# A change to a kernel

A Trainium2 kernel in raw Bass. Each change is traced through the code before it is run; then its result is given, and at the end why.

## The inputs

From the reference program:

~~~python
kernel_name = 'mk_xattn_ffn_d1_seqx_r8_72af74'
~~~

The reference program's inputs, by name, type and shape:

~~~text
x: float32 [4, 512, 128]
ctx_1024: float32 [4, 77, 128]
L0_xattn_Wq: float32 [128, 128]
L0_xattn_Wk: float32 [128, 128]
L0_xattn_Wv: float32 [128, 128]
L0_xattn_gru_wih: float32 [384, 128]
L0_xattn_gru_whh: float32 [384, 128]
L0_xattn_gru_bih: float32 [384]
L0_xattn_gru_bhh: float32 [384]
L0_xattn_slot_norm_w: float32 [128]
L0_xattn_input_norm_w: float32 [128]
L0_ffn_Wg: float32 [128, 8]
L0_ffn_Wu: float32 [8, 128, 256]
L0_ffn_Wd: float32 [8, 256, 128]
L0_ffn_W1: float32 [128, 256]
L0_ffn_W2: float32 [256, 128]
~~~

## The kernel

This version passes the check below. Parts that the changes do not touch are left out, as marked.

~~~python
import concourse.bass as bass
from concourse import mybir
from contextlib import ExitStack
def slot_attention_moe_kernel(nc: bass.Bass, x, ctx_in, Wq, Wk, Wv, Wih, Whh, bih, bhh,
                              slot_w, input_w, Wg, Wu, Wd, W1, W2, out):
    fp32 = mybir.dt.float32
    f32r = mybir.dt.float32r
    ALU = mybir.AluOpType
    ACT = mybir.ActivationFunctionType
    AX = mybir.AxisListType
    B, S, D = x.shape
    M = ctx_in.shape[1]
    E, _, F = Wu.shape
    P = 128
    NT = S // P
    ROUNDS = 3
    STEPS = ROUNDS * B
    LAST = STEPS - B
    SCALE = float(D) ** -0.5
    RMS_EPS, SUM_EPS, LN_EPS = 1e-6, 1e-6, 1e-5
    FH = F // P
    NF = (E + 1) * FH
    NX = E * FH
    GATES = 3 * D
    NQ = 2 * NT
    WCOLS = 2 * NF * P
    WPART = WCOLS // LAST
    ROUTE = 9
    LAG = 4
    UPR, GR, HLR = 3, 3, 6
    VLOW = [0, 1, 3, 6, 9, 13, 16]
    GLOW = [f for f in range(NF) if f not in VLOW]
    ctx = ExitStack()
    with ctx:
        def sb(name, shape, dt=fp32):
            return ctx.enter_context(nc.sbuf_tensor(name, shape, dt))
        def sem(name):
            return ctx.enter_context(nc.semaphore(name))
        def sems(names):
            return [sem(n) for n in names.split()]
# ... lines 41 to 50 left out
        w_lo = sb("w_lo", [P, WCOLS], f32r)
        w_up = w_ffn[:, 0:NF * P].rearrange("p (n f) -> p n f", f=P)
        w_down = w_ffn[:, NF * P:WCOLS].rearrange("p (n d) -> p n d", d=D)
        ident = sb("ident", [P, P])
        ones = sb("ones", [P, 1])
# ... lines 56 to 59 left out
        earlier = sb("earlier", [P, E, E])
# ... lines 61 to 124 left out
        cw_hl = sb("cw_hl", [P, NT, 2, E], f32r)
        cw_row = sb("cw_row", [2 * E, B * S], f32r)
        g = work[:, 0:GR, :]
        gc = work[:, GR:2 * GR, :]
        y_t = work[:, 8, :]
        y_out = h_t[:].rearrange("p b (j d) -> p (b j) d", d=D)
        bank = [ctx.enter_context(nc.psum_tensor(f"bank{i}", [P, S], fp32)) for i in range(8)]
        SMALL, SCORE, RMSB, SUMB, RB, ZB, HNB, XNB = bank
        VALS = [bank[4], bank[5], bank[7], bank[4]]
        T, MID, Y = bank[1], bank[2], bank[7]
        UP = [bank[0], bank[3], bank[4]]
        CB = [bank[5], bank[6]]
# ... lines 137 to 163 left out
        h_turned, x1_ready, xn_hi_ready, xn_lo_ready, logits_done = sems(
            "h_turned x1_ready xn_hi_ready xn_lo_ready logits_done")
        route, gap_arg, gap_ready, cw_chain, cw_split, cw_turned, cwrow_ready = sems(
            "route gap_arg gap_ready cw_chain cw_split cw_turned cwrow_ready")
        up_done, cw_spread, gelu_done, scaled, g_hi_ready, v_lo_ready, g_lo_ready, down_done = sems(
            "up_done cw_spread gelu_done scaled g_hi_ready v_lo_ready g_lo_ready down_done")
# ... lines 170 to 174 left out
        def _(sp):
# ... lines 176 to 183 left out
            sp.dma_start(w_up[:, 0:FH, :], W1.rearrange("d (h f) -> d h f", f=P)).then_inc(in_ffn, 16)
            sp.dma_start(w_ffn[:, FH * P:NF * P].rearrange("d (e f) -> d e f", e=E),
                         Wu.rearrange("e d f -> d e f")).then_inc(in_ffn, 16)
            sp.dma_start(w_down[:, 0:FH, :], W2.rearrange("(h f) d -> f h d", f=P)).then_inc(in_ffn, 16)
            sp.dma_start(w_down[:, FH:NF, :], Wd.rearrange("e (h f) d -> f (e h) d", f=P)).then_inc(in_ffn, 16)
            sp.dma_start(wg_sb[:], Wg).then_inc(in_wg, 16)
            for c in range(B):
# ... lines 191 to 194 left out
        def _(pool):
# ... lines 196 to 206 left out
            def ln_pow(n, slot):
                pool.wait_ge(ln_var, n + 1)
                nc.gpsimd.tensor_tensor(ln_r[:, slot, :], var_e[:, slot, :], powers[:], ALU.pow).then_inc(ln_rstd, 1)
            def low_half(s, b):
                pool.wait_ge(hi_ready, s + 1)
                nc.gpsimd.tensor_tensor(in_lo[:, b * S:(b + 1) * S], h_t[:, b, :],
                                        in_hi[:, b * S:(b + 1) * S].bitcast(fp32), ALU.subtract).then_inc(lo_ready, 1)
            def body(k, b, lo):
                on = lambda first, last: lo is None or first <= lo <= last
                if on(-2, STEPS - 3):
                    pool.wait_ge(rms_arg, k + 3)
# ... lines 218 to 222 left out
                if on(1, LAST):
                    part = bass.ds((k - 1) * WPART, WPART)
                    nc.gpsimd.tensor_tensor(w_lo[:, part], w_ffn[:, part], w_hi[:, part].bitcast(fp32),
                                            ALU.subtract).then_inc(w_lo_ready, 1)
# ... lines 227 to 238 left out
            with pool.Fori(1, LAST - B + 2, B) as i:
                for j in range(B):
                    body(i + j, (1 + j) % B, None)
            for k in range(LAST + 1, STEPS - 1):
                body(k, k % B, k)
            ln_pow(B, 0)
            def difference(s):
                pool.wait_ge(n_act, s + 1)
                pool.wait_ge(zd_ready, s)
                b = s % B
                nc.gpsimd.tensor_tensor(diff[:], h_t[:, b, :], nn[:, b % 2, :], ALU.subtract).then_inc(diff_ready, 1)
            difference(STEPS - 2)
            def chunk(c, static):
                for f in GLOW:
                    if f == 8 and static == 0:
                        difference(STEPS - 1)
                    if f == 5 and static != B - 1:
                        ln_pow(B + c + 1, 0)
                    pool.wait_ge(g_hi_ready, NF * c + f + 1)
                    nc.gpsimd.tensor_tensor(g_lo[:, f % HLR, :], gc[:, f % GR, :], g_hi[:, f % HLR, :].bitcast(fp32),
                                            ALU.subtract).then_inc(g_lo_ready, 1)
            chunk(0, 0)
            with pool.Fori(1, B - 1) as c:
                chunk(c, None)
            chunk(B - 1, B - 1)
        @block.scalar
        def _(act):
# ... lines 266 to 272 left out
            act.wait_ge(ctx_turned, 1)
            nc.scalar.activation(ctx_t[:], bank[3][:, 0:B * M], ACT.Copy).then_inc(ctx_copied, 1)
            def first_slots(b):
                act.wait_ge(ln_turned, b + 1)
                nc.scalar.activation(h_t[:, b, :], bank[6 + b % 2][:], ACT.Copy).then_inc(ln_copied, 1)
            def square(s, b, lo):
                if lo is None or lo >= B:
                    act.wait_ge(h_ready, s - B + 1)
                else:
                    act.wait_ge(ln_copied, s + 1)
                nc.scalar.activation(sq[:, b % 2, :], h_t[:, b, :], ACT.Square).then_inc(sq_ready, 1)
            def high_half(b):
                nc.scalar.activation(in_hi[:, b * S:(b + 1) * S], h_t[:, b, :], ACT.Copy).then_inc(hi_ready, 1)
            def vals_high(b):
                act.wait_ge(vals_done, b + 1)
                nc.scalar.activation(vals_hi[0:M, b, :], VALS[b][0:M, 0:GATES], ACT.Copy,
                                     scale=ctx_rms[:, b:b + 1]).then_inc(vals_hi_ready, 1)
            def candidate(s, p):
                act.wait_ge(pre_ready, s + 1)
                nc.scalar.activation(nn[:, p, :], pre[:], ACT.Tanh, bias=cols[:, 2:3]).then_inc(n_act, 1)
            def body(k, b, lo, fill=lambda: None):
                on = lambda first, last: lo is None or first <= lo <= last
                if on(0, STEPS - 1):
                    act.wait_ge(attn_ready, k + 1)
                    nc.scalar.activation(attn_hi[0:M, b % 2, :], attn[:], ACT.Copy).then_inc(attn_hi_ready, 1)
                if on(-1, STEPS - 2):
                    p = (b + 1) % 2
# ... lines 300 to 317 left out
                    act.wait_ge(z_done, k + 1)
                    nc.scalar.activation(tz[:, b % 2, :], ZB[:], ACT.Tanh, scale=0.5, bias=half_b[:, 1:2]).then_inc(z_act, 1)
                if on(-2, STEPS - 3):
                    act.wait_ge(rms_spread, k + 3)
                    nc.scalar.activation(rms_b[:], RMSB[0:M, :], ACT.Copy).then_inc(rms_copied, 1)
                if on(0, STEPS - 4):
                    square(k + 3, (b + 3) % B, None if lo is None else lo + 3)
            def context_sums():
                act.wait_ge(in_ctx, 16)
                for b in range(B):
                    nc.scalar.activation(ctx_sq[:, b * D:(b + 1) * D], ctx_tok[:, b, :], ACT.Square,
                                         accum_out=ctx_ss[:, b:b + 1]).then_inc(ctx_squared, 1)
            def first_values():
                act.wait_ge(pads_zeroed, 1)
                vals_high(0)
                vals_high(1)
                vals_high(2)
                first_slots(2)
                square(2, 2, 2)
            act.wait_ge(keyw_done, 1)
            act.wait_ge(cols_copied, 1)
            nc.scalar.activation(key_w[:], bank[1][:, 0:D], ACT.Copy, scale=cols[:, 7:8]).then_inc(keyw_ready, 1)
            first_slots(0)
            square(0, 0, 0)
            body(-2, (-2) % B, -2, context_sums)
            act.wait_ge(gru_turned, 1)
            nc.scalar.activation(wih_t[:], bank[4][:, 0:GATES], ACT.Copy).then_inc(wih_ready, 1)
            first_slots(1)
            square(1, 1, 1)
            act.wait_ge(gru_turned, 2)
            nc.scalar.activation(whh_hi[:], bank[5][:, 0:GATES], ACT.Copy).then_inc(whh_hi_ready, 1)
            act.wait_ge(valw_done, 1)
            nc.scalar.activation(val_w[:], bank[3][:, 0:GATES], ACT.Copy, scale=cols[:, 7:8]).then_inc(valw_ready, 1)
            act.wait_ge(ctx_rstd, 1)
            body(-1, (-1) % B, -1, first_values)
            vals_high(3)
            act.wait_ge(pads_zeroed, 2)
            act.wait_ge(bias_ready, 1)
            body(0, 0, 0, lambda: first_slots(3))
            with act.Fori(1, LAST - B + 2, B) as i:
                for j in range(B):
                    body(i + j, (1 + j) % B, None)
            def expert_input(b):
                act.wait_ge(ln_turned, B + b + 1)
                nc.scalar.activation(xn_t[:], MID[:], ACT.Copy).then_inc(ln_copied, 1)
                nc.scalar.activation(in_hi[:, bass.ds(b * S, S)], MID[:], ACT.Copy).then_inc(xn_hi_ready, 1)
            def load_table():
                nc.scalar.activation(warm[:], ones[:], ACT.Gelu)
            for k in range(LAST + 1, STEPS - 2):
                body(k, k % B, k)
            body(STEPS - 2, (STEPS - 2) % B, STEPS - 2, load_table)
            body(STEPS - 1, (STEPS - 1) % B, STEPS - 1, lambda: expert_input(0))
            def gap(b):
                act.wait_ge(gap_arg, b + 1)
                nc.scalar.activation(tgap[:], arg[:], ACT.Tanh).then_inc(gap_ready, 1)
            def hidden_high(c, f, wrapped):
                if f >= FH:
                    act.wait_ge(scaled, NX * c + f - FH + 1)
                if f >= HLR or wrapped:
                    act.wait_ge(down_done, NF * c + f - HLR + 1)
                if f == 0 and not wrapped:
                    act.wait_ge(xn_done, STEPS)
                src = gc if f >= FH else g
                nc.scalar.activation(g_hi[:, f % HLR, :], src[:, f % GR, :], ACT.Copy).then_inc(g_hi_ready, 1)
            def copy_y(c):
                act.wait_ge(down_done, NF * (c + 1))
                nc.scalar.activation(y_t, Y[:], ACT.Copy).then_inc(y_copied, 1)
            def chunk(c, static):
                for f in range(NF):
                    if f == 2 and static == 0:
                        gap(0)
                    if f == 3 and static == 0:
                        candidate(STEPS - 1, (STEPS - 1) % 2)
                    if f == LAG and static != 0:
                        copy_y(c - 1)
                    if f == 9 and static != B - 1:
                        expert_input(c + 1)
                    if f == 15 and static != B - 1:
                        gap(c + 1)
                    if GR <= f < GR + FH:
                        act.wait_ge(v_lo_ready, len(VLOW) * c + f - GR + 1)
                    if f == 17 and static != B - 1:
                        act.wait_ge(cw_turned, c + 2)
                    act.wait_ge(up_done, NF * c + f + 1)
                    nc.scalar.activation(g[:, f % GR, :], UP[f % UPR][:], ACT.Gelu).then_inc(gelu_done, 1)
                    if f:
                        if f == 1 or f == 2:
                            act.wait_ge(gelu_done, NF * c + f)
                        hidden_high(c, f - 1, static != 0)
                    if f == 17 and static != B - 1:
                        nc.scalar.activation(cw_row[:, bass.ds((c + 1) * S, S)], MID[0:2 * E, :],
                                             ACT.Copy).then_inc(cwrow_ready, 1)
                hidden_high(c, NF - 1, static != 0)
            chunk(0, 0)
            with act.Fori(1, B - 1) as c:
                chunk(c, None)
            chunk(B - 1, B - 1)
            copy_y(B - 1)
        @block.vector
        def _(dve):
            nc.vector.memset(w_hi[:, 0:S].bitcast(fp32), 0.0).then_inc(idle_ready, 1)
            nc.vector.memset(ones[:], 1.0).then_inc(ones_ready, 1)
            nc.vector.memset(powers[:], -0.5).then_inc(powers_ready, 1)
            nc.vector.memset(fac[:, NT:NQ], 1.0).then_inc(fac_set, 1)
            dve.wait_ge(ident_ready, 1)
            nc.vector.tensor_tensor(sel_sum[:], ident[0:2 * NQ, 0:NQ], ident[0:2 * NQ, NQ:2 * NQ],
                                    ALU.add).then_inc(selsum_ready, 1)
            dve.wait_ge(selsum_ready, 1)
            nc.vector.tensor_copy(sel[:], sel_sum[:].unsqueeze(2).broadcast_to([2 * NQ, NQ, P])).then_inc(sel_ready, 1)
            def rows_at(b, j):
                return x_tok[:, bass.ds(b * NT + j, 1), :].rearrange("p o d -> p (o d)")
            def ln_spread(slot, b):
                for j in range(NT):
                    nc.vector.bn_stats(bn[:, slot, j, :], rows_at(b, j)).then_inc(ln_stats, 1)
            def ln_gather(slot):
                for j in range(NT):
                    nc.vector.bn_aggr(mv[:, slot, j, :], bn[:, slot, j, :]).then_inc(ln_mv, 1)
            def ln_args(n, slot):
                dve.wait_ge(ln_mv, NT * (n + 1))
                nc.vector.tensor_scalar(var_e[:, slot, :], mv[:, slot, :, 1], LN_EPS, None, ALU.add).then_inc(ln_var, 1)
            def ln_stat(n, slot, b):
                ln_spread(slot, b)
                dve.wait_ge(ln_stats, NT * (n + 1))
                ln_gather(slot)
                ln_args(n, slot)
            def normalise(n, slot, b, turned):
                dve.wait_ge(ln_rstd, n + 1)
                if turned is not None:
                    dve.wait_ge(ln_turned, turned)
                for j in range(NT):
                    last = nc.vector.tensor_scalar(xn_tok[:, slot, j, :], rows_at(b, j), mv[:, slot, j, 0:1],
                                                   ln_r[:, slot, j:j + 1], ALU.subtract, ALU.mult)
                last.then_inc(ln_scaled, 1)
            dve.wait_ge(in_x[0], 16)
            ln_stat(0, 0, 0)
            normalise(0, 0, 0, None)
            dve.wait_ge(cols_done, 1)
            nc.vector.tensor_copy(cols[:], bank[2][:, 0:8]).then_inc(cols_copied, 1)
            dve.wait_ge(in_x[1], 16)
            ln_stat(1, 1, 1)
            def split_keys():
                dve.wait_ge(keys_done, 1)
                nc.vector.tensor_scalar(keys[:], bank[5][:, 0:B * M], cols[:, 6:7], SCALE,
                                        ALU.mult, ALU.mult).then_inc(keys_copied, 1)
                dve.wait_ge(keys_copied, 1)
                nc.vector.tensor_copy(keys_hi[:], keys[:]).then_inc(keys_hi_ready, 1)
                dve.wait_ge(keys_hi_ready, 1)
                nc.vector.tensor_tensor(keys_lo[:], keys[:], keys_hi[:].bitcast(fp32), ALU.subtract).then_inc(keys_ready, 1)
            def vals_low(b):
                if b == 0:
                    dve.wait_ge(pads_zeroed, 3)
                dve.wait_ge(vals_hi_ready, b + 1)
                nc.vector.scalar_tensor_tensor(vals_lo[0:M, b, :], VALS[b][0:M, 0:GATES], ctx_rms[:, b:b + 1],
                                               vals_hi[0:M, b, :].bitcast(fp32), ALU.mult, ALU.subtract).then_inc(vals_ready, 1)
            def reset(s):
                dve.wait_ge(r_act, s + 1)
                dve.wait_ge(hn_act, s + 1)
                nc.vector.scalar_tensor_tensor(rn[:], tr[:], 1.0, hn[:], ALU.add, ALU.mult).then_inc(rn_ready, 1)
            def argument(s):
                dve.wait_ge(xn_done, s + 1)
                dve.wait_ge(rn_ready, s + 1)
                nc.vector.tensor_tensor(pre[:], rn[:], XNB[:], ALU.add).then_inc(pre_ready, 1)
            def difference(s, b):
                dve.wait_ge(n_act, s + 1)
                nc.vector.tensor_tensor(diff[:], h_t[:, b, :], nn[:, b % 2, :], ALU.subtract).then_inc(diff_ready, 1)
            def scaled_difference(s, b):
                dve.wait_ge(diff_ready, s + 1)
                nc.vector.scalar_tensor_tensor(zd[:], tz[:, b % 2, :], 1.0, diff[:], ALU.add, ALU.mult).then_inc(zd_ready, 1)
            def new_slots(s, b):
                dve.wait_ge(zd_ready, s + 1)
                nc.vector.scalar_tensor_tensor(h_t[:, b, :], zd[:], 0.5, nn[:, b % 2, :],
                                               ALU.mult, ALU.add).then_inc(h_ready, 1)
            def weights_low(s, p, first):
                dve.wait_ge(attn_hi_ready, s + 1)
                if first:
                    dve.wait_ge(pads_zeroed, 4)
                nc.vector.tensor_tensor(attn_lo[0:M, p, :], attn[:], attn_hi[0:M, p, :].bitcast(fp32),
                                        ALU.subtract).then_inc(attn_split, 1)
            def weights(s, p):
                nc.vector.scalar_tensor_tensor(attn[:], expo[:, p, :], rsum[:, p:p + 1], SUMB[0:M, :],
                                               ALU.mult, ALU.mult).then_inc(attn_ready, 1)
            def row_arguments():
                dve.wait_ge(ln_stats, NT * (B + 1))
                ln_gather(0)
                ln_args(B, 0)
            def body(k, b, lo, fills=()):
                on = lambda first, last: lo is None or first <= lo <= last
                fill = lambda i: fills[i]() if i < len(fills) and fills[i] else None
                if on(0, STEPS - 1):
                    dve.wait_ge(sum_spread, k + 1)
# ... lines 508 to 514 left out
                if on(-1, STEPS - 2):
                    p = (b + 1) % 2
                    bn_ = (b + 1) % B
                    nc.vector.tensor_tensor_reduce(out=score[:, p, :], in0=SCORE[0:M, :], in1=rms_b[:], scale=1.0,
                                                   scalar=-3.0e38, op0=ALU.mult, op1=ALU.max,
                                                   accum_out=smax[:, p:p + 1]).then_inc(score_ready, 1)
                    if lo == -1:
                        dve.wait_ge(ctx_rstd, 1)
                    dve.wait_ge(score_ready, k + 2)
                    nc.vector.tensor_scalar(nmax[:, p:p + 1], smax[:, p:p + 1], ctx_rms[:, bn_:bn_ + 1], -1.0,
                                            ALU.mult, ALU.mult).then_inc(nmax_ready, 1)
                if on(1, STEPS - 2):
                    reset(k - 1)
                fill(0)
                if on(-2, STEPS - 3):
                    dve.wait_ge(sq_summed, k + 3)
                    nc.vector.tensor_scalar(stat[:, 0:NT], SMALL[:, 0:NT], 1.0 / D, RMS_EPS,
                                            ALU.mult, ALU.add).then_inc(rms_arg, 1)
                if on(1, LAST):
                    if lo is None or lo == 1:
                        dve.wait_ge(in_ffn, 64)
                    part = bass.ds((k - 1) * WPART, WPART)
                    nc.vector.tensor_scalar(w_hi[:, part], w_ffn[:, part], 1.0, None, ALU.mult).then_inc(w_hi_ready, 1)
                if on(-1, STEPS - 2):
                    p = (b + 1) % 2
# ... lines 540 to 548 left out
                if on(-1, STEPS - 2):
                    dve.wait_ge(attn_summed, k + 2)
                    nc.vector.tensor_scalar(stat[:, NT:NQ], SMALL[:, NT:NQ], SUM_EPS, None, ALU.add).then_inc(sum_arg, 1)
                    dve.wait_ge(sum_arg, k + 2)
                    nc.vector.reciprocal(fac[:, NT:NQ], stat[:, NT:NQ]).then_inc(sum_ready, 1)
# ... lines 554 to 576 left out
                fill(2)
            body(-2, (-2) % B, -2, (None, split_keys))
            dve.wait_ge(ctx_squared, B)
            nc.vector.tensor_scalar(ctx_ms[:], ctx_ss[:], 1.0 / D, RMS_EPS, ALU.mult, ALU.add).then_inc(ctx_mean, 1)
            normalise(1, 1, 1, None)
            dve.wait_ge(in_x[2], 16)
            ln_stat(2, 0, 2)
            def second_norm():
                dve.wait_ge(whh_hi_ready, 1)
                nc.vector.tensor_tensor(whh_lo[:], bank[5][:, 0:GATES], whh_hi[:].bitcast(fp32),
                                        ALU.subtract).then_inc(whh_ready, 1)
                normalise(2, 0, 2, 1)
            def first_values():
                nc.vector.tensor_tensor(half_b[:, 0:2], cols[:, 0:2], cols[:, 3:5], ALU.add).then_inc(bias_sum, 1)
                nc.vector.tensor_copy(half_b[:, 2:3], cols[:, 5:6]).then_inc(bias_sum, 1)
                dve.wait_ge(in_x[3], 16)
                ln_spread(1, 3)
                vals_low(0)
                dve.wait_ge(bias_sum, 2)
                nc.vector.tensor_scalar(half_b[:], half_b[:], 0.5, None, ALU.mult).then_inc(bias_ready, 1)
            def last_norm():
                vals_low(3)
                normalise(3, 1, 3, 2)
            body(-1, (-1) % B, -1, (second_norm, first_values))
            dve.wait_ge(ln_stats, NT * B)
            ln_gather(1)
            vals_low(1)
            ln_args(3, 1)
            vals_low(2)
            body(0, 0, 0, (last_norm,))
            with dve.Fori(1, LAST - B + 2, B) as i:
                for j in range(B):
                    body(i + j, (1 + j) % B, None)
            def residual(b, turned=T):
                dve.wait_ge(h_turned, b + 1)
                nc.vector.tensor_tensor(x_tok[:, b * NT:(b + 1) * NT, :], x_tok[:, b * NT:(b + 1) * NT, :],
                                        turned[:].rearrange("p (j d) -> p j d", d=D), ALU.add).then_inc(x1_ready, 1)
            def input_low(b):
                dve.wait_ge(xn_hi_ready, b + 1)
                own = bass.ds(b * S, S)
                nc.vector.tensor_tensor(in_lo[:, own], xn_t[:], in_hi[:, own].bitcast(fp32),
                                        ALU.subtract).then_inc(xn_lo_ready, 1)
            def compare_logits(b):
                own = lg[:].unsqueeze(3).broadcast_to([P, NT, E, E])
                other = lg[:].unsqueeze(2).broadcast_to([P, NT, E, E])
                dve.wait_ge(logits_done, b + 1)
                nc.vector.tensor_copy(lg[:], T[:, 0:NT * E].rearrange("p (j e) -> p j e", e=E)).then_inc(route, 1)
                dve.wait_ge(route, ROUTE * b + 1)
                nc.vector.tensor_tensor(eq[:], other, own, ALU.is_equal).then_inc(route, 1)
                nc.vector.tensor_tensor(gt[:], other, own, ALU.is_gt).then_inc(route, 1)
            def break_ties(b):
                flat = lambda t: t[:].rearrange("p j e f -> p j (e f)")
                dve.wait_ge(route, ROUTE * b + 2)
                nc.vector.tensor_tensor(flat(tie), flat(eq), earlier[:].rearrange("p e f -> p (e f)").unsqueeze(1)
                                        .broadcast_to([P, NT, E * E]), ALU.mult).then_inc(route, 1)
                dve.wait_ge(route, ROUTE * b + 4)
                nc.vector.tensor_tensor(flat(ahead), flat(tie), flat(gt), ALU.add).then_inc(route, 1)
            def sum_of_two(b):
                dve.wait_ge(route, ROUTE * b + 5)
                nc.vector.reduce_sum(rank[:], ahead[:], AX.X).then_inc(route, 1)
                dve.wait_ge(route, ROUTE * b + 6)
                nc.vector.scalar_tensor_tensor(top[:], rank[:], 1.5, lg[:], ALU.is_lt, ALU.mult).then_inc(route, 1)
                nc.vector.tensor_scalar(half_top[:], rank[:], 1.5, 0.5, ALU.is_lt, ALU.mult).then_inc(route, 1)
                dve.wait_ge(route, ROUTE * b + 7)
                nc.vector.reduce_sum(pair[:], top[:], AX.X).then_inc(route, 1)
                dve.wait_ge(route, ROUTE * b + 9)
                nc.vector.scalar_tensor_tensor(arg[:], pair[:].unsqueeze(2).broadcast_to([P, NT, E]), -0.5, lg[:],
                                               ALU.mult, ALU.add).then_inc(gap_arg, 1)
            def weigh_experts(b, first):
                dve.wait_ge(gap_ready, b + 1)
                nc.vector.scalar_tensor_tensor(cw[:], tgap[:], 1.0, half_top[:], ALU.add, ALU.mult).then_inc(cw_chain, 1)
                dve.wait_ge(cw_chain, 2 * b + 1)
                if not first:
                    dve.wait_ge(cw_turned, b)
                nc.vector.tensor_copy(cw_hl[:, :, 0, :], cw[:]).then_inc(cw_chain, 1)
                dve.wait_ge(cw_chain, 2 * b + 2)
                nc.vector.tensor_tensor(cw_hl[:, :, 1, :], cw[:], cw_hl[:, :, 0, :].bitcast(fp32),
                                        ALU.subtract).then_inc(cw_split, 1)
            def weight_rows(b):
                dve.wait_ge(cw_turned, b + 1)
                nc.vector.tensor_scalar(cw_row[:, bass.ds(b * S, S)], MID[0:2 * E, :], 1.0, None,
                                        ALU.mult).then_inc(cwrow_ready, 1)
            def row_statistics():
                dve.wait_ge(x1_ready, 1)
                ln_spread(0, 0)
            for k in range(LAST + 1, STEPS - 2):
                body(k, k % B, k)
            body(STEPS - 2, (STEPS - 2) % B, STEPS - 2, (lambda: residual(0, MID), row_statistics))
            body(STEPS - 1, (STEPS - 1) % B, STEPS - 1, (lambda: normalise(B, 0, 0, 3),))
            input_low(0)
            scaled_difference(STEPS - 3, (STEPS - 3) % B)
            dve.wait_ge(mask_ready, 1)
            compare_logits(0)
            break_ties(0)
            sum_of_two(0)
            reset(STEPS - 1)
            weigh_experts(0, True)
            new_slots(STEPS - 3, (STEPS - 3) % B)
            weight_rows(0)
            argument(STEPS - 1)
            def store(c):
                dve.wait_ge(y_turned, c + 1)
                own = bass.ds(c * NT, NT)
                nc.vector.tensor_tensor(y_out[:, own, :], x_tok[:, own, :], T[:].rearrange("p (j d) -> p j d", d=D),
                                        ALU.add).then_inc(y_added, 1)
            def low_half(c, f):
                dve.wait_ge(g_hi_ready, NF * c + f + 1)
                src = gc if f >= FH else g
                nc.vector.tensor_tensor(g_lo[:, f % HLR, :], src[:, f % GR, :], g_hi[:, f % HLR, :].bitcast(fp32),
                                        ALU.subtract).then_inc(v_lo_ready, 1)
            def between(c, f, static):
                last, prepare = STEPS - 1, static != B - 1
                if static == 0:
                    if f == 2:
                        residual(1)
                    if f == 5:
                        scaled_difference(last - 1, (last - 1) % B)
                    if f == 8:
                        new_slots(last - 1, (last - 1) % B)
                    if f == 10:
                        scaled_difference(last, last % B)
                    if f == 14:
                        residual(2)
                    if f == 16:
                        new_slots(last, last % B)
                    if f == 17:
                        residual(3)
                elif f == 5:
                    store(c - 1)
                if not prepare:
                    return
                if f == 3 or (f == 0 and static != 0):
                    if static == 0:
                        dve.wait_ge(x1_ready, 2)
                        tiles = range(NT)
                    elif f == 0:
                        dve.wait_ge(x1_ready, B)
                        tiles = range(NT // 2)
                    else:
                        tiles = range(NT // 2, NT)
                    for j in tiles:
                        nc.vector.bn_stats(bn[:, 0, j, :], rows_at(c + 1, j)).then_inc(ln_stats, 1)
                if f == 4:
                    ln_gather(0)
                    ln_args(B + c + 1, 0)
                if f == 6:
                    normalise(B + c + 1, 0, c + 1, B + c + 1)
                if f == 9:
                    input_low(c + 1)
                if f == 11:
                    compare_logits(c + 1)
                if f == 12:
                    break_ties(c + 1)
                if f == 13:
# ... lines 731 to 733 left out
            def chunk(c, static):
                for f in range(NF):
                    if f >= FH:
                        e = (f - FH) // FH
                        if f == 4 and static != B - 1:
                            dve.wait_ge(ln_stats, NT * (B + c + 2))
                        if f % FH == 0:
                            dve.wait_ge(cw_spread, E * c + e + 1)
                        if f < FH + GR:
                            if static != 0:
                                prior = NF - GR + f % GR
                                if prior in VLOW:
                                    dve.wait_ge(v_lo_ready, len(VLOW) * (c - 1) + VLOW.index(prior) + 1)
                                else:
                                    dve.wait_ge(g_lo_ready, len(GLOW) * (c - 1) + GLOW.index(prior) + 1)
                        elif f - GR in VLOW:
                            dve.wait_ge(v_lo_ready, len(VLOW) * c + VLOW.index(f - GR) + 1)
                        else:
                            dve.wait_ge(g_lo_ready, len(GLOW) * c + GLOW.index(f - GR) + 1)
                        dve.wait_ge(gelu_done, NF * c + f + 1)
                        nc.vector.tensor_tensor(gc[:, f % GR, :], g[:, f % GR, :], CB[e % 2][:],
                                                ALU.mult).then_inc(scaled, 1)
                    if f - 1 in VLOW:
                        low_half(c, f - 1)
                    between(c, f, static)
            chunk(0, 0)
            with dve.Fori(1, B - 1) as c:
                chunk(c, None)
            chunk(B - 1, B - 1)
            store(B - 1)
        @block.tensor
        def _(pe):
            def split_mm(dst, w_h, w_l, a_h, a_l, start=True, stop=True):
                nc.tensor.matmul(dst, w_h, a_l, start=start, stop=False)
                nc.tensor.matmul(dst, w_l, a_h, start=False, stop=False)
                return nc.tensor.matmul(dst, w_h, a_h, start=False, stop=stop)
            def idle(dst, n):
                for _ in range(n):
                    nc.tensor.matmul(dst[:], w_hi[:, 0:P], w_hi[:, 0:S], start=True, stop=True)
            pe.wait_ge(idle_ready, 1)
            idle(bank[7], 8)
# ... lines 775 to 779 left out
            pe.wait_ge(in_wkq, 32)
            nc.tensor.matmul(bank[1][:, 0:D], wk_nat[:], wq_nat[:], start=True, stop=True).then_inc(keyw_done, 1)
            idle(bank[7], 3)
            def turn_gru(n):
                pe.wait_ge(in_gru[n], 16)
                if n == 1:
                    pe.wait_ge(keys_copied, 1)
                for a in range(3):
                    last = nc.tensor.transpose(bank[4 + n][:, a * P:(a + 1) * P], gru_nat[:, 3 * n + a, :], ident[:])
                last.then_inc(gru_turned, 1)
            def turn_norm(n, slot, dst):
                pe.wait_ge(ln_scaled, n + 1)
                for j in range(NT):
                    last = nc.tensor.transpose(dst[:, j * P:(j + 1) * P], xn_tok[:, slot, j, :], ident[:])
                last.then_inc(ln_turned, 1)
            def project_values(b):
                nc.tensor.matmul(VALS[b][0:M, 0:GATES], ctx_t[:, b * M:(b + 1) * M], val_w[:],
                                 start=True, stop=True).then_inc(vals_done, 1)
            pe.wait_ge(in_rows, 64)
            nc.tensor.transpose(bank[2][:, 0:8], rows[:], ident[0:8, 0:8]).then_inc(cols_done, 1)
# ... lines 800 to 803 left out
            pe.wait_ge(keyw_ready, 1)
            nc.tensor.matmul(bank[5][:, 0:B * M], key_w[:], ctx_t[:], start=True, stop=True).then_inc(keys_done, 1)
            idle(bank[7], 4)
            def body(k, b, lo, fills=()):
                on = lambda first, last: lo is None or first <= lo <= last
                fill = lambda i: fills[i]() if i < len(fills) and fills[i] else None
                def hidden(dst, n, b, stop):
                    own = slice(b * S, (b + 1) * S)
                    cols_of = slice(n * D, (n + 1) * D)
                    return split_mm(dst[:], whh_hi[:, cols_of], whh_lo[:, cols_of], in_hi[:, own], in_lo[:, own],
                                    stop=stop)
                def scores(s):
                    n = (b + 2) % B
                    pe.wait_ge(lo_ready, s + 1)
                    split_mm(SCORE[0:M, :], keys_hi[:, n * M:(n + 1) * M], keys_lo[:, n * M:(n + 1) * M],
                             in_hi[:, n * S:(n + 1) * S], in_lo[:, n * S:(n + 1) * S]).then_inc(scores_done, 1)
                def context(dst, n, start):
                    cols_of = slice(n * D, (n + 1) * D)
                    return split_mm(dst[:], vals_hi[:, b, cols_of], vals_lo[:, b, cols_of], attn_hi[:, b % 2, :],
                                    attn_lo[:, b % 2, :], start=start)
# ... lines 824 to 827 left out
                if on(-2, STEPS - 3):
                    pe.wait_ge(sq_ready, k + 3)
                    for j in range(NT):
                        last = nc.tensor.matmul(SMALL[:, j:j + 1], sq[:, b % 2, j * P:(j + 1) * P], ones[:],
                                                start=True, stop=True)
                    last.then_inc(sq_summed, 1)
                if on(0, STEPS - 1):
                    if on(1, STEPS - 1):
                        pe.wait_ge(hn_act, k)
                    hidden(HNB, 2, b, True).then_inc(hn_done, 1)
                    if lo == 0:
                        pe.wait_ge(vals_ready, B)
                    hidden(RB, 0, b, False)
                fill(0)
                if on(-1, STEPS - 2):
                    p = (b + 1) % 2
                    pe.wait_ge(rsum_ready, k + 2)
                    for j in range(NT):
                        last = nc.tensor.matmul(SMALL[:, NT + j:NT + j + 1], expo[:, p, j * P:(j + 1) * P],
                                                rsum[:, p:p + 1], start=True, stop=True)
                    last.then_inc(attn_summed, 1)
                fill(1)
# ... lines 850 to 861 left out
                if on(-2, STEPS - 3):
                    for j in range(NT):
                        last = nc.tensor.matmul(RMSB[:, j * P:(j + 1) * P], sel[:, j, :], fac_row[:],
                                                start=True, stop=True)
                    last.then_inc(rms_spread, 1)
                if lo == -2:
                    pe.wait_ge(keys_ready, 1)
                    scores(0)
                if on(-1, STEPS - 2):
                    for j in range(NT):
                        last = nc.tensor.matmul(SUMB[:, j * P:(j + 1) * P], sel[:, NT + j, :], fac_row[:],
                                                start=True, stop=True)
                    last.then_inc(sum_spread, 1)
                if lo == -1:
                    scores(1)
                if on(0, STEPS - 1):
                    if on(1, STEPS - 1):
                        pe.wait_ge(pre_ready, k)
                    if lo == 0:
                        pe.wait_ge(ln_copied, B)
                    context(XNB, 2, True).then_inc(xn_done, 1)
            pe.wait_ge(ones_ready, 1)
            pe.wait_ge(sel_ready, 1)
            def first_values():
                pe.wait_ge(valw_ready, 1)
                pe.wait_ge(whh_ready, 1)
                for b in range(3):
                    project_values(b)
            def fourth_values():
                pe.wait_ge(vals_ready, 1)
                project_values(3)
            def fourth_slots():
                pe.wait_ge(vals_ready, 3)
                turn_norm(3, 1, bank[7])
            body(-2, (-2) % B, -2, (None, lambda: idle(bank[7], 6)))
            turn_norm(1, 1, bank[7])
            turn_gru(1)
            pe.wait_ge(in_wv, 16)
            pe.wait_ge(wih_ready, 1)
            nc.tensor.matmul(bank[3][:, 0:GATES], wv_nat[:], wih_t[:], start=True, stop=True).then_inc(valw_done, 1)
            idle(bank[4], 4)
            body(-1, (-1) % B, -1, (first_values, lambda: turn_norm(2, 0, bank[6]), fourth_values))
            pe.wait_ge(vals_ready, 2)
            pe.wait_ge(ln_copied, 3)
            body(0, 0, 0, (None, fourth_slots))
            with pe.Fori(1, LAST - B + 2, B) as i:
                for j in range(B):
                    body(i + j, (1 + j) % B, None)
            def turn_h(b, dst=T):
                pe.wait_ge(h_ready, STEPS - B + b + 1)
# ... lines 912 to 919 left out
                for j in range(NT):
                    last = nc.tensor.transpose(dst[:, j * P:(j + 1) * P], h_t[:, b, j * P:(j + 1) * P], ident[:])
                last.then_inc(h_turned, 1)
            def logits(b):
                pe.wait_ge(xn_hi_ready, b + 1)
                for j in range(NT):
                    last = nc.tensor.matmul(T[:, j * E:(j + 1) * E], xn_t[:, j * P:(j + 1) * P], wg_sb[:],
                                            start=True, stop=True)
                last.then_inc(logits_done, 1)
            def turn_weights(b):
                pe.wait_ge(cw_split, b + 1)
                for j in range(NT):
                    last = nc.tensor.transpose(MID[0:2 * E, j * P:(j + 1) * P],
                                               cw_hl[:, j, :, :].rearrange("p a e -> p (a e)").bitcast(fp32), ident[:])
                last.then_inc(cw_turned, 1)
            def up(c, f, first):
                own = bass.ds(c * S, S)
                n = slice(f * P, (f + 1) * P)
                if f == 0:
                    pe.wait_ge(xn_lo_ready, c + 1)
                if f >= FH and f % FH == 0:
                    e = f // FH - 1
                    if e == 0:
                        if not first:
                            pe.wait_ge(cwrow_ready, c + 1)
                            pe.wait_ge(scaled, NX * c)
                    else:
                        if e >= 2 or not first:
                            pe.wait_ge(scaled, NX * c + FH * (e - 1))
                if f >= UPR or not first:
                    pe.wait_ge(gelu_done, NF * c + f - UPR + 1)
                split_mm(UP[f % UPR][:], w_hi[:, n], w_lo[:, n], in_hi[:, own], in_lo[:, own]).then_inc(up_done, 1)
                if f >= FH and f % FH == 0 and not (first and f <= 2 * FH):
                    spread_weights(c, f // FH - 1)
            def spread_weights(c, e):
                nc.tensor.matmul(CB[e % 2][:], sel[:, e, :], cw_row[:, bass.ds(c * S, S)],
                                 start=True, stop=True).then_inc(cw_spread, 1)
            def down(c, f, static):
                if f in VLOW:
                    pe.wait_ge(v_lo_ready, len(VLOW) * c + VLOW.index(f) + 1)
                else:
                    pe.wait_ge(g_lo_ready, len(GLOW) * c + GLOW.index(f) + 1)
                if f == 0 and static != 0:
                    pe.wait_ge(y_copied, c)
                n = slice((NF + f) * P, (NF + f + 1) * P)
                split_mm(Y[:], w_hi[:, n], w_lo[:, n], g_hi[:, f % HLR, :], g_lo[:, f % HLR, :],
                         start=f == 0, stop=f == NF - 1).then_inc(down_done, 1)
            def turn_y(c):
                pe.wait_ge(y_copied, c + 1)
                for j in range(NT):
                    last = nc.tensor.transpose(T[:, j * P:(j + 1) * P], y_t[:, j * P:(j + 1) * P], ident[:])
                last.then_inc(y_turned, 1)
            def chunk(c, static):
                ahead_too = static != B - 1
                for f in range(NF):
                    if f + LAG < NF:
                        up(c, f + LAG, static == 0)
                    elif ahead_too:
                        up(c + 1, f + LAG - NF, False)
                    if f == 0 and static == 0:
                        turn_weights(0)
                        pe.wait_ge(cwrow_ready, 1)
                        pe.wait_ge(z_act, STEPS)
                        pe.wait_ge(hn_act, STEPS)
                        spread_weights(0, 0)
                        spread_weights(0, 1)
                        pe.wait_ge(pre_ready, STEPS)
                    down(c, f, static)
                    if f == 1 and static != 0:
                        turn_y(c - 1)
                    if f == 0 and static == 0:
                        turn_h(1)
                    if f == 10 and static == 0:
                        turn_h(2)
                    if f == 5 and ahead_too:
                        turn_norm(B + c + 1, 0, MID)
                    if f == 8 and ahead_too:
                        if static == 0:
                            pe.wait_ge(x1_ready, 2)
                        else:
                            pe.wait_ge(y_added, c)
                        logits(c + 1)
                    if f == 15 and static == 0:
                        turn_h(3)
                    if f == 13 and ahead_too:
                        turn_weights(c + 1)
            for k in range(LAST + 1, STEPS - 2):
                body(k, k % B, k)
            turn_h(0, MID)
            body(STEPS - 2, (STEPS - 2) % B, STEPS - 2)
            def first_norm():
                pe.wait_ge(x1_ready, 1)
                turn_norm(B, 0, MID)
            def first_logits():
                pe.wait_ge(in_wg, 16)
                pe.wait_ge(score_ready, STEPS)
                logits(0)
            body(STEPS - 1, (STEPS - 1) % B, STEPS - 1, (None, first_norm, first_logits))
            pe.wait_ge(w_lo_ready, LAST)
            up(0, 0, True)
            up(0, 1, True)
            pe.wait_ge(r_act, STEPS)
            up(0, 2, True)
            up(0, 3, True)
            chunk(0, 0)
            with pe.Fori(1, B - 1) as c:
                chunk(c, None)
            chunk(B - 1, B - 1)
            turn_y(B - 1)
_INS = ['x', 'ctx_1024', 'L0_xattn_Wq', 'L0_xattn_Wk', 'L0_xattn_Wv', 'L0_xattn_gru_wih', 'L0_xattn_gru_whh',
        'L0_xattn_gru_bih', 'L0_xattn_gru_bhh', 'L0_xattn_slot_norm_w', 'L0_xattn_input_norm_w',
        'L0_ffn_Wg', 'L0_ffn_Wu', 'L0_ffn_Wd', 'L0_ffn_W1', 'L0_ffn_W2']
_OUTS = [((4, 512, 128), 'float32')]
def kernel(**inputs):
    import numpy as _np
    import concourse.bacc as _bacc
    from concourse import mybir as _mybir
# ... lines 1037 to 1039 left out
    for name in _INS:
        a = _np.ascontiguousarray(inputs[name])
        arrays[f"in_{name}_dram"] = a
        args.append(nc.dram_tensor(f"in_{name}_dram", a.shape, _mybir.dt.from_np(a.dtype), kind="ExternalInput").ap())
    for i, (shape, dtype) in enumerate(_OUTS):
        dt = _mybir.dt.from_np(_np.dtype(dtype))
        args.append(nc.dram_tensor(f"out_{i}_dram", shape, dt, kind="ExternalOutput").ap())
# ... lines 1047 to 1050 left out
~~~

## The check

Each version is built for the chip and then run in the instruction-level simulator with its race detector on. The run must end, and the outputs must be finite and agree with the reference within bounds. A version can fail by a data race, a semaphore race, a deadlock, NaN or inf, wrong values, a read of memory that it has not written, or a refusal by the build. The simulator fills memory that was never written with NaN and refuses most reads of bytes that still belong to an earlier tile.

## Change 1, to the kernel above

~~~diff
--- before.py
+++ after.py
@@ -370,6 +370,8 @@
             def gap(b):
                 act.wait_ge(gap_arg, b + 1)
                 nc.scalar.activation(tgap[:], arg[:], ACT.Tanh).then_inc(gap_ready, 1)
+            def weight_rows(b):
+                nc.scalar.activation(cw_row[:, bass.ds(b * S, S)], MID[0:2 * E, :], ACT.Copy).then_inc(cwrow_ready, 1)
             def hidden_high(c, f, wrapped):
                 if f >= FH:
                     act.wait_ge(scaled, NX * c + f - FH + 1)
@@ -387,6 +389,8 @@
                     if f == 2 and static == 0:
                         gap(0)
                     if f == 3 and static == 0:
+                        act.wait_ge(cw_turned, 1)
+                        weight_rows(0)
                         candidate(STEPS - 1, (STEPS - 1) % 2)
                     if f == LAG and static != 0:
                         copy_y(c - 1)
@@ -405,8 +409,7 @@
                             act.wait_ge(gelu_done, NF * c + f)
                         hidden_high(c, f - 1, static != 0)
                     if f == 17 and static != B - 1:
-                        nc.scalar.activation(cw_row[:, bass.ds((c + 1) * S, S)], MID[0:2 * E, :],
-                                             ACT.Copy).then_inc(cwrow_ready, 1)
+                        weight_rows(c + 1)
                 hidden_high(c, NF - 1, static != 0)
             chunk(0, 0)
             with act.Fori(1, B - 1) as c:
@@ -652,10 +655,6 @@
                 dve.wait_ge(cw_chain, 2 * b + 2)
                 nc.vector.tensor_tensor(cw_hl[:, :, 1, :], cw[:], cw_hl[:, :, 0, :].bitcast(fp32),
                                         ALU.subtract).then_inc(cw_split, 1)
-            def weight_rows(b):
-                dve.wait_ge(cw_turned, b + 1)
-                nc.vector.tensor_scalar(cw_row[:, bass.ds(b * S, S)], MID[0:2 * E, :], 1.0, None,
-                                        ALU.mult).then_inc(cwrow_ready, 1)
             def row_statistics():
                 dve.wait_ge(x1_ready, 1)
                 ln_spread(0, 0)
@@ -672,7 +671,6 @@
             reset(STEPS - 1)
             weigh_experts(0, True)
             new_slots(STEPS - 3, (STEPS - 3) % B)
-            weight_rows(0)
             argument(STEPS - 1)
             def store(c):
                 dve.wait_ge(y_turned, c + 1)
@@ -973,11 +971,13 @@
                 ahead_too = static != B - 1
                 for f in range(NF):
                     if f + LAG < NF:
-                        up(c, f + LAG, static == 0)
+                        if static != 0 or f != 1:
+                            up(c, f + LAG, static == 0)
                     elif ahead_too:
                         up(c + 1, f + LAG - NF, False)
                     if f == 0 and static == 0:
                         turn_weights(0)
+                        up(c, f + LAG + 1, True)
                         pe.wait_ge(cwrow_ready, 1)
                         pe.wait_ge(z_act, STEPS)
                         pe.wait_ge(hn_act, STEPS)
~~~

### Trace

1. The hunks in order.
   - ACT, new helper `weight_rows(b)`: a Copy from `MID[0:2 * E, :]` (bank 2) to a `cw_row` slice, incrementing `cwrow_ready`.
   - ACT `chunk`, f == 3, static 0: adds `act.wait_ge(cw_turned, 1)` and `weight_rows(0)` before `candidate(STEPS - 1, ...)`.
   - ACT f == 17: the inline copy becomes `weight_rows(c + 1)`.
   - DVE: the helper `weight_rows`, with its wait on `cw_turned`, is removed.
   - DVE: the call `weight_rows(0)` before `argument(STEPS - 1)` is removed.
   - PE `chunk(0, 0)`: `up(0, 5)` moves from f = 1 to f = 0, between `turn_weights(0)` and the wait on `cwrow_ready`. It touches UP[2] (bank 4), `gelu_done` and `up_done`.

2. Constants. B = 4 and S = 512, so NT = 4, NQ = 8, STEPS = 12 and LAST = 8. `sel` spans 2·NQ = 16 partitions and contracts with `cw_row` of 2·E rows, so E = 8. VLOW and `f == 17` fit NF = 18, so FH = 2 and NX = 16.

3. Operands of the new ACT call. It reads fp32 PSUM and writes an f32r SBUF tile over 16 partitions, with `bass.ds(0, 512)` as the slice. The Trainium skill's PSUM page lets ScalarE read PSUM, and the destination is SBUF. `bass.ds` with a Python integer is the form the removed DVE call used for b = 0. A Copy at unit scale gives the same value as the removed multiply by 1.0, with `cw_row` still rounded to f32r.

4. Does ACT read MID after its write? `turn_weights(0)` makes four transposes into `MID[0:16, ...]`, and the last increments `cw_turned`. PE matmuls complete in program order, so `cw_turned` >= 1 means all four have landed. ACT waits for exactly 1 before the read. The next `cw_turned` increment is at PE f = 13, so the wait is met by one known increment.

5. Who writes MID next, and is it held behind the ACT read? `turn_norm(B + 1, 0, MID)` is at PE f = 5. Formerly the DVE read preceded `normalise` on the DVE queue; that argument is gone. PE now passes `pe.wait_ge(cwrow_ready, 1)` at f = 0, and that increment comes from the ACT read's completion. Bank 2 is outside UP (0, 3, 4), CB (5, 6), Y (7) and T (1). PE touches no bank 2 between `turn_weights(0)` and that wait, since `up(0, 5)` goes to bank 4. No collision there.

6. `cwrow_ready` counts. ACT alone increments it now: 1 at f = 3 of chunk 0, then c + 2 at each f = 17. PE waits for 1 and, in `up` with e = 0 and not first, for c + 1. For chunk 1 that is 2, produced at ACT f = 17 of chunk 0. The former two-engine increments have become one ordered series.

7. Can the moved `up(0, 5)` stall for ever? Since f % FH = 1 it has no `scaled` wait and no spread; it waits only for `gelu_done` >= 5 - 3 + 1 = 3.
   - gelu(0) needs `up_done` 1, gelu(1) needs 2, gelu(2) needs 3. PE issues ups 0, 1, 2 and 3 before the chunk.
   - `hidden_high(0, 0)` waits for `xn_done` 12, from the last PE body.
   - `gap(0)` precedes gelu(2) and waits for `gap_arg` 1 from `sum_of_two(0)`, which rests on `logits(0)`, also in the last PE body.
   - None of these needs `cw_turned` or anything later on PE.

   So `gelu_done` reaches 3 before ACT reaches the f == 3 wait. Had the up been f = 6, it would wait on gelu(3), which sits behind the new wait; f = 5 does not.

8. Can ACT f == 3 stall? `cw_turned` 1 needs `cw_split` 1 from `weigh_experts(0, True)`, which needs `gap_ready` 1 from ACT f = 2. Before `turn_weights(0)` PE has only `up(0, 4)`, which needs `gelu_done` 2. Then `candidate(11)` needs `pre_ready` 12: `argument(11)` needs `xn_done` 12 and `rn_ready` 12 from `reset(11)`. DVE no longer waits for the turn there, so that path got shorter.

9. Continue by hand. PE passes `cwrow_ready`, spreads e = 0 and 1, passes `pre_ready` 12, then `down(0, 0)` needs `v_lo_ready` 1. DVE f = 1 runs `low_half(0, 0)` after `g_hi_ready` 1, set at ACT f = 1. PE `turn_h(1)` needs `h_ready` 10, set by `new_slots(9)` before the DVE chunk. DVE f = 2 needs `cw_spread` 1 and `gelu_done` 3, then `low_half(0, 1)`, then `residual(1)` with `h_turned` 2. PE f = 1 skips its up and runs `down(0, 1)` with `v_lo_ready` 2. PE f = 2 runs `up(0, 6)`: `scaled` >= 2 and `gelu_done` >= 4. ACT gelu(3) needs `v_lo_ready` 1 and `up_done` 4, and DVE f = 3 then scales the second. ACT f = 5 needs `up_done` 6, already given by `up(0, 5)`. No cycle.

10. Is any up lost or doubled? `if static != 0 or f != 1` skips only chunk 0, f = 1; `static` None in the loop still calls it. `up_done` still counts 5, 6, 7 for f = 4, 5, 6, so ACT's counts name the same matmuls. `up(0, 5)` overwrites bank 4 after gelu(2) has read it (`gelu_done` 3). The earlier RB content was released by `r_act` before `up(0, 2)`.

11. What did the removed DVE wait on `cw_turned` also protect?
    - `argument(11)` overwrites `pre`, read by the candidate of step 10. That candidate's place in the ACT body is in left-out lines; but `weigh_experts(0)` still waits `gap_ready` 1, an ACT completion after all ACT bodies, and ACT is strict FIFO.
    - Overwriting `cw_hl` for b = 1: `dve.wait_ge(cw_turned, b)` in `weigh_experts` remains.
    - Overwriting `cw` for b = 1: DVE passes `cw_spread` 1 first, which follows `cwrow_ready`, `cw_turned` and `cw_split`.

12. What did the DVE increment of `cwrow_ready` give PE? It proved DVE past `new_slots(9)`. Now PE reaches the spreads knowing only `cw_split`. The spreads write banks 5 and 6, last read as ZB and HNB and held by `z_act` 12 and `hn_act` 12; `argument(11)` reads bank 7, and `pe.wait_ge(pre_ready, STEPS)` still precedes `down(0, 0)`. `turn_h(1)` writes T, last read by `compare_logits(0)`, which precedes `cw_split` and `pre_ready`.

13. Does the delayed candidate disturb `nn`? It writes `nn[:, 1]`, last read for step 9 by `new_slots(9)`, ahead of `argument(11)`; its `pre_ready` 12 wait covers that. Pool's `difference(11)` waits `n_act` 12 and DVE's step 11 uses come at f = 10 and 16, so later work is only delayed.

14. `between`, `turn_h`, `body` and `kernel` are partly unseen, so a leftover use of the DVE name `weight_rows` cannot be excluded by reading. The printed ACT line at f == 17 fills the rows of every later c, so a DVE call there would not fit the `cwrow_ready` counts.

15. Forecast: a pass is expected. The riskiest new access is ACT's read of bank 2 in `weight_rows(0)`; it is closed by `act.wait_ge(cw_turned, 1)` before it and `pe.wait_ge(cwrow_ready, 1)` ahead of the next MID write. The moved up is released by `gelu_done` 3, which precedes the new ACT wait.

Verdict before the run: it passes the check (chance of passing: 90 in 100).

### Result

The version passed the check.

## Why change 1 passed

A near version failed with a data race:

~~~text
PsumBankConflict: PSUM bank conflict (core 0): Activation READ(bank4) and the earlier PE WRITE(bank4) both use PSUM bank 4, partitions 0-31, and nothing orders them: the earlier instruction is PE instruction #563 and engine Activation is only synchronized with PE instructions through #560.
Prior Instruction I-2480 :  PE Matmult out=[dt.float32@bank4_set:[[512, 128], [1, 512]]] in=[dt.float32r@in_hi_set+512:[[2048, 128], [1, 512]], dt.float32r@w_hi_set+2944:[[4608, 128], [1, 128]]] start_tensor_calc=False stop_tensor_calc=True tile_size=(128, 128) tile_position=(0, 0)  update:S[up_done]++1
[cut]
~~~

From that version to this one:

~~~diff
--- before.py
+++ after.py
@@ -971,6 +971,7 @@
                 ahead_too = static != B - 1
                 for f in range(NF):
-                    if f + LAG < NF and not (static == 0 and f == 1):
-                        up(c, f + LAG, static == 0)
+                    if f + LAG < NF:
+                        if static != 0 or f != 1:
+                            up(c, f + LAG, static == 0)
                     elif ahead_too:
                         up(c + 1, f + LAG - NF, False)
~~~

The easiest place to break is the skip of `up(0, 5)` at f = 1 of the first chunk, because the call has moved to f = 0. In the passing version the test `if static != 0 or f != 1:` is nested under `if f + LAG < NF:`, so at f = 1 the outer branch is taken and nothing is issued.

The near version put the skip into the outer condition. There the false condition fell through to `elif ahead_too:` and issued `up(1, 1 + 4 - 18, False)`, that is f = -13. In Python `-13 % 3` is 2, so it wrote `UP[2]`, bank 4. The column slice starts at -1664 of 4608, which is 2944, and c = 1 gives offset 512. The message prints `w_hi_set+2944`, `in_hi_set+512`, bank 4 and `S[up_done]++1`. The stray call waited only for `gelu_done` >= 18 - 13 - 3 + 1 = 3, so it did not wait for the Gelu that reads `up(0, 5)` out of bank 4. That Gelu is likely the Activation READ; the printed part does not name it.

The rule is stated in the message: two engines' accesses to one PSUM bank and partitions need an order. In the passing version each later bank 4 write comes from a real f, whose `gelu_done` wait names the bank's previous reader.

On a chip. No chip run of this version is shown, and a pass in the simulator leaves that open.

The trace in hindsight. Step 10 decided it: `if static != 0 or f != 1` skips one call and the `up_done` count still names the same matmuls. It did not test the `elif ahead_too:` beneath, which is where the near version broke. Step 15 ranked ACT's read of bank 2 as the riskiest new access; no run shows that read failing. 

The pass settles, for the simulator, the moved `cw_row` copy, the earlier `up(0, 5)` and the absence of a cycle. It also settles that no stale DVE use of `weight_rows` stops the build, the doubt of step 14. Steps 11 and 12 lean partly on left-out `body` and `turn_h` lines.

To carry over. When one call is skipped in an `if`/`elif` chain, check whether the skip test makes the condition false and so enters the `elif`, and compute the index that the branch would then use.
